# A change to a kernel

A Trainium2 kernel in raw Bass. Each change is traced through the code before it is run; then its result is given, and at the end why.

## The inputs

The reference program's inputs, by name, type and shape:

~~~text
x: float32 [32, 112, 256]
ctx_1024: float32 [32, 375, 256]
mask_BxS2_bk1: bool [32, 375]
L0_attn_q_a: float32 [16, 256, 64]
L0_attn_q_b: float32 [16, 64, 16]
L0_attn_k_a: float32 [16, 256, 64]
L0_attn_k_b: float32 [16, 64, 16]
L0_attn_v_w: float32 [256, 256]
L0_attn_v_b: float32 [256]
L0_attn_o_w: float32 [256, 256]
L0_attn_o_b: float32 [256]
L0_xattn_Wq: float32 [256, 512]
L0_xattn_Wkv: float32 [256, 1024]
L0_xattn_Wo: float32 [512, 256]
L0_xattn_ln_x_g: float32 [256]
L0_xattn_ln_x_b: float32 [256]
L0_xattn_ln_l_g: float32 [256]
L0_xattn_ln_l_b: float32 [256]
L0_xattn_ln_o_g: float32 [256]
L0_xattn_ln_o_b: float32 [256]
L0_ffn_router_w: float32 [256, 8]
L0_ffn_router_b: float32 [8]
L0_ffn_W1: float32 [8, 256, 128]
L0_ffn_b1: float32 [8, 128]
L0_ffn_W2: float32 [8, 128, 256]
L0_ffn_b2: float32 [8, 256]
L1_attn_W_DQ: float32 [256, 64]
L1_attn_W_UQ: float32 [64, 256]
L1_attn_W_QR: float32 [64, 128]
L1_attn_W_DKV: float32 [256, 64]
L1_attn_W_UK: float32 [64, 256]
L1_attn_W_UV: float32 [64, 256]
L1_attn_W_KR: float32 [256, 8]
L1_attn_W_O: float32 [256, 256]
L1_xattn_Wq: float32 [256, 256]
L1_xattn_Wk: float32 [256, 256]
L1_xattn_Wv: float32 [256, 256]
L1_xattn_Wo: float32 [256, 256]
L1_xattn_bo: float32 [256]
L1_ffn_wq: float32 [256, 256]
L1_ffn_wk: float32 [256, 256]
L1_ffn_wv: float32 [256, 256]
L1_ffn_wp: float32 [256, 256]
L1_ffn_wo: float32 [256, 256]
L1_ffn_ln1_g: float32 [256]
L1_ffn_ln1_b: float32 [256]
L1_ffn_ln2_g: float32 [256]
L1_ffn_ln2_b: float32 [256]
L1_ffn_sel_w: float32 [256, 32]
L1_ffn_keys: float32 [32, 256, 128]
L1_ffn_values: float32 [32, 128, 256]
~~~

## The kernel

This version passes the check below. Parts that the changes do not touch are left out, as marked.

~~~python
from contextlib import ExitStack
import numpy as np
import concourse.bass as bass
from concourse import mybir
F32 = mybir.dt.float32
U8 = mybir.dt.uint8
ACT = mybir.ActivationFunctionType
ALU = mybir.AluOpType
AX_X = mybir.AxisListType.X
P = 128
T = 112
D = 256
# ... lines 13 to 15 left out
SLOT = 32
# ... lines 17 to 22 left out
XH, XD = 8, 64
# ... lines 24 to 38 left out
CAUSAL_W = CONST["keep1T"][0]
# ... lines 40 to 47 left out
for _name, _width in (("earlier", T), ("upto", E1), ("slot0", E1), ("reply", 4 * K1), ("step", TOKENS // P), ("tile", PADDED), ("limit", TILES)):
# ... lines 49 to 51 left out
E0, K0 = 8, 2
# ... lines 53 to 118 left out
    def __init__(self, eng, sem, once=None):
        self.eng, self.sem, self.once = eng, sem, once
# ... lines 121 to 136 left out
    def link(self, ins):
        self.eng.wait_ge(self.sem, self.inc(ins))
# ... lines 139 to 142 left out
def over(eng, n, body, chain=None):
# ... lines 144 to 160 left out
def at_least(eng, sem, n):
    if not isinstance(n, int) or n > 0:
        eng.wait_ge(sem, n)
# ... lines 164 to 185 left out
def decoder(nc, t):
    NB = t["x"].shape[0]
    whole = ExitStack()
    with whole:
        def allocators(stack, tag):
            def sb(name, shape, dt=F32):
                return stack.enter_context(nc.sbuf_tensor(f"{tag}_{name}", shape, dt))
            def psum(name, shape=(P, 512)):
                return stack.enter_context(nc.psum_tensor(f"{tag}_{name}", list(shape), F32))
# ... lines 195 to 200 left out
            def sem(name):
                sems.append(nc.alloc_semaphore(f"{tag}_{name}"))
                return sems[-1]
            return sb, psum, sem
        sb, _, _ = allocators(whole, "g")
        X = sb("residual", [P, NB, D])
        C = sb("constants", [P, CONST_W])
        half = sb("minus_half", [P, 4])
        def const(name, parts=P):
            at, width = CONST[name]
            return C[0:parts, at:at + width]
        G = dict(NB=NB, X=X, constants=C, const=const, half=half, alloc=allocators, t=t)
        with ExitStack() as layer1:
# ... lines 214 to 220 left out
            W1, ahead = layer1_weights(nc, G, layer1)
            with ExitStack() as ffn:
                M = first_weights(nc, G, ffn, W1)
# ... lines 224 to 238 left out
def load_layer0(nc, G, stack, background):
    t, NB = G["t"], G["NB"]
    sb, _, sem = G["alloc"](stack, "w0")
# ... lines 242 to 260 left out
    with ExitStack() as own:
        sbt, psum, sem = G["alloc"](own, "p0")
        low = {n: (sbt(f"{n}a", [P, H // 2, D]), sbt(f"{n}b", [P, H // 2, 2 * HD])) for n in ("q", "k")}
        bank = [psum(f"bank{i}") for i in range(4)]
# ... lines 265 to 278 left out
        def _(act):
# ... lines 280 to 284 left out
            loads = [(G["constants"][:, 0:CAUSAL_W], t["constants"][:, 0:CAUSAL_W]),
# ... lines 286 to 335 left out
def frames(eng, NB, body, chain=None, ahead=AHEAD, behind=BEHIND, turns=2, unroll=None):
# ... lines 337 to 354 left out
def attention(nc, G, stack, cfg):
    NB, const = G["NB"], G["const"]
    plan = cfg.plan
    U = plan.units
    sb, psum, sem = G["alloc"](stack, cfg.tag)
# ... lines 360 to 404 left out
        chain = Chain(pool, pool_chain)
# ... lines 406 to 440 left out
    def _(act):
        cfg.act_start(act)
        def body(e, par):
            for s in range(U):
# ... lines 445 to 450 left out
                if unit(e, s, cfg.exp_lag):
# ... lines 452 to 458 left out
                    for h in range(nh):
                        cols = slice(h * wk, (h + 1) * wk)
                        ins = nc.scalar.activation(probs[u % 2][0:T, cols], src[0:T, cols], ACT.Exp, scale=cfg.scale,
                                                   bias=minus_top[0:T, u % 2, h:h + 1],
# ... lines 463 to 474 left out
        chain = Chain(dve, dve_chain, once=dve_once)
# ... lines 476 to 512 left out
        self.grouped, self.until, self.NB = grouped, until, NB
# ... lines 514 to 525 left out
def stream(nc, G, stack, cfg):
    NB, plan = G["NB"], cfg.plan
    sb, psum, sem = G["alloc"](stack, cfg.tag)
# ... lines 529 to 532 left out
    cfg.psum = psum
# ... lines 534 to 568 left out
        chain = Chain(dve, dve_chain, once=dve_once)
# ... lines 570 to 584 left out
        self.X, self.const = G["X"], G["const"]
        self.NB = G["NB"]
# ... lines 587 to 596 left out
    def allocate_norm(self, sb, sem, tag=""):
# ... lines 598 to 605 left out
        self.nc.gpsimd.tensor_tensor(n.rstd[0:T, :], n.var[0:T, :], self.G["half"][0:T, 0:1],
                                     ALU.pow).then_inc(n.rstd_ready, 1)
# ... lines 608 to 612 left out
        bank = ring.claim(pe, c, e)
# ... lines 614 to 674 left out
        bank = self.ring.claim(pe, c, body)
# ... lines 676 to 681 left out
        bank = self.ring.claim(pe, c, body)
# ... lines 683 to 690 left out
        bank = self.ring.claim(pe, c, body)
# ... lines 692 to 696 left out
        bank = self.ring.take(act, c, body)
        self.ring.freed(self.nc.scalar.activation(dst, src_of(bank), ACT.Copy), c)
class FirstDispatch:
    Q, SENT, ROOMS = 4, 28, 2
    GROUPED = ("gnorm", "gpow", "gscale", "gT0", "gT1", "route", "choose1", "rank", "choose2", "choose3")
    UNTIL = dict.fromkeys(("tag", "gcopy", "gs0", "gs1"), SENT)
    PE = ("gT0", "gT1", "route", "rank")
    ACT = ("gT0", "gT1", "route", "gcopy")
    DVE = ("gstats", "gnorm", "gscale", "route", "choose1", "choose2", "choose3", "tag")
    POOL = ("gpow", "gs0", "gs1")
    def __init__(self, nc, G, stack, M, W, W1):
        self.nc, self.G, self.M = nc, G, M
        sb, _, _ = G["alloc"](stack, "d0")
        Q, E, K, NB = self.Q, E0, K0, G["NB"]
# ... lines 711 to 714 left out
        self.gates = flat["rv"][:, 0:NB * E].rearrange("p (b e) -> p b e", e=E)
# ... lines 716 to 755 left out
    def room(self, b):
        return self.rows[0:T, K0 * (b % self.ROOMS):K0 * (b % self.ROOMS) + K0, :]
# ... lines 758 to 761 left out
            gp.tensor_tensor(self.rstd[0:T, :], self.var[0:T, :], self.G["half"][0:T, 0:self.Q], ALU.pow).then_inc(self.rstd_ready, 1)
# ... lines 763 to 775 left out
        nc, ring, phase, Q, E = self.nc, self.phase.ring, self.phase, self.Q, E0
        bank = ring.claim(pe, c, 0)
# ... lines 778 to 801 left out
        nc, phase, Q = self.nc, self.phase, self.Q
# ... lines 803 to 813 left out
    def dve(self, dve, name, b, c, chain):
        nc, ring, phase, Q, E, K = self.nc, self.phase.ring, self.phase, self.Q, E0, K0
        X, g = self.G["X"], b // Q
# ... lines 817 to 846 left out
        elif name == "choose1":
# ... lines 848 to 868 left out
            gates = self.gates[0:T, g * Q:(g + 1) * Q, :]
# ... lines 870 to 895 left out
class LatentAttention(Phase):
# ... lines 897 to 957 left out
            self.nc.gpsimd.tensor_tensor(self.crstd[0:CK, :], self.cvar[0:CK, :], self.G["half"][0:CK, 0:CC],
                                         ALU.pow).then_inc(self.crstd_ready, 1)
# ... lines 960 to 975 left out
    def pe(self, pe, name, b, par, c, body):
# ... lines 977 to 1016 left out
        elif name in ("s0", "s1", "s2", "s3"):
# ... lines 1018 to 1022 left out
            for i in range(2):
                half = slice(XD * i, XD * (i + 1))
# ... lines 1025 to 1036 left out
        elif name in ("heads0", "heads1"):
            bank = ring.claim(pe, c, body)
            half = int(name[5])
# ... lines 1040 to 1060 left out
    def act(self, act, name, b, par, c, body):
# ... lines 1062 to 1064 left out
        elif name in ("ctx0", "ctx1"):
            f = int(name[3])
            bank = ring.take(act, c, body)
            ring.freed(nc.scalar.activation(self.kv[:, f, 0:S2], bank[:, 0:S2], ACT.Identity,
                                            bias=W["lnx"][:, 1, f:f + 1], scale=W["lnx"][:, 0, f:f + 1]), c)
        elif name == "lat":
            bank = ring.take(act, c, body)
            for f in range(DC):
                ins = nc.scalar.activation(self.kv[:, f, S2:S2 + T], bank[:, f * T:(f + 1) * T], ACT.Identity,
                                           bias=W["lnl"][:, 1, f:f + 1], scale=W["lnl"][:, 0, f:f + 1])
            ring.freed(ins, c)
        elif name in ("q0", "q1"):
            half = slice(2 * int(name[1]), 2 * int(name[1]) + 2)
# ... lines 1078 to 1089 left out
        elif name in ("s0", "s1", "s2", "s3"):
            m = int(name[1])
            act.wait_ge(self.tops_ready, b * 4 + m + 1)
            for i in range(2):
                u = 2 * m + i
                nc.scalar.activation(self.probs[u % 6][0:T, :], self.held[m % 2][0:T, i, :], ACT.Exp, scale=self.scale,
                                     bias=self.minus_top[0:T, m % 2, i:i + 1],
# ... lines 1097 to 1101 left out
    def arrived(self, eng):
        eng.wait_ge(self.W["cross"]["loaded"], 16 * len(self.W["cross"]["loads"]))
# ... lines 1104 to 1112 left out
    def dve(self, dve, name, b, par, c, body, chain):
        nc, ring, X = self.nc, self.ring, self.X
# ... lines 1115 to 1117 left out
        elif name == "stats":
            self.norm_stats(self.norm, X[0:T, b, :], chain)
            dve.wait_ge(self.ctx_loaded[par], loads(b, par))
# ... lines 1121 to 1128 left out
        elif name in ("s0", "s1", "s2", "s3"):
            m = int(name[1])
            if m == 0:
                dve.wait_ge(self.mask_loaded[par], loads(b, par))
# ... lines 1133 to 1159 left out
        elif name in ("heads0", "heads1"):
            half = int(name[5])
# ... lines 1162 to 1183 left out
def load_context(W, G, sp, batches, before_reuse=None):
    def load(b, par, before=None):
# ... lines 1186 to 1189 left out
        sp.dma_start(W["mask"][par][0:T, :], G["t"]["mask"][b].partition_broadcast(T)).then_inc(W["mask_loaded"][par], 16)
# ... lines 1191 to 1200 left out
def loads(b, par):
# ... lines 1202 to 1211 left out
        bank = self.ring.claim(pe, c, body)
# ... lines 1213 to 1220 left out
        bank = self.ring.claim(pe, c, body)
# ... lines 1222 to 1227 left out
        bank = self.ring.claim(pe, c, body)
# ... lines 1229 to 1242 left out
        bank = self.ring.claim(pe, c, body)
# ... lines 1244 to 1249 left out
        bank = self.ring.claim(pe, c, body)
# ... lines 1251 to 1257 left out
        bank = self.ring.claim(pe, c, body)
# ... lines 1259 to 1271 left out
        bank = ring.take(dve, c, body)
# ... lines 1273 to 1278 left out
        bank = self.ring.take(dve, c, body)
        self.ring.freed(self.nc.vector.tensor_tensor(self.X[0:T, b, :], bank[0:T, 0:D], self.X[0:T, b, :], ALU.add), c)
class CausalAttention(Streamed):
# ... lines 1282 to 1303 left out
    def sync(self, sp):
# ... lines 1305 to 1315 left out
        sp.dma_start(slots[E0 * REGION:E0 * REGION + P, :], empty[:, :]).then_inc(self.G["emptied0"], 16)
    def soon_arrived(self, eng):
        eng.wait_ge(self.W["soon"]["loaded"], 16 * len(self.W["soon"]["loads"]))
# ... lines 1319 to 1356 left out
    def act(self, act, name, b, par, c, body):
# ... lines 1358 to 1381 left out
        elif name == "onT":
# ... lines 1383 to 1386 left out
            for f in range(DC):
                ins = nc.scalar.activation(self.normedT[:, f, :], bank[:, f * T:(f + 1) * T], ACT.Identity,
                                           bias=self.W["vb"][:, f:f + 1])
            ring.freed(ins, c)
    def dve(self, dve, name, b, par, c, body, chain):
        nc, ring, X = self.nc, self.ring, self.X
# ... lines 1393 to 1396 left out
        elif name == "scale":
            self.reuse(dve, "xT", b)
            self.norm_scale(dve, self.norm, b, self.xn[0:T, :], X[0:T, b, :]).then_inc(self.xn_ready, 1)
# ... lines 1400 to 1402 left out
        elif name == "bias":
            nc.vector.tensor_tensor(X[0:T, b, :], X[0:T, b, :], self.W["ob"][0:T, :], ALU.add).then_inc(self.x_biased, 1)
        elif name == "bound":
            dve.wait_ge(self.scored, b + 1)
            at_least(dve, self.exped, b)
            nc.vector.scalar_tensor_tensor(
                self.held[0:T, :, :].rearrange("t (j i) k -> t j (i k)", j=HS),
                self.scores[0:T, :].rearrange("t (j c) -> t j c", c=512)[:, :, 0:4 * T], -BIG,
                bc(self.const("keep0", T), 1, HS), ALU.max, ALU.min).then_inc(self.bounded, 1)
# ... lines 1412 to 1423 left out
class RotaryAttention(Streamed):
# ... lines 1425 to 1445 left out
    def sync(self, sp):
# ... lines 1447 to 1449 left out
        sp.wait_ge(late["loaded"], 16 * len(late["loads"]))
# ... lines 1451 to 1531 left out
    def dve(self, dve, name, b, par, c, body, chain):
        nc, ring, X, const = self.nc, self.ring, self.X, self.const
        if name == "stats":
            self.norm_stats(self.norm, X[0:T, b, :], chain)
        elif name == "scale":
            self.reuse(dve, "xT", b)
            self.norm_scale(dve, self.norm, b, self.xn[0:T, :], X[0:T, b, :]).then_inc(self.xn_ready, 1)
# ... lines 1539 to 1541 left out
        elif name == "bound":
            dve.wait_ge(self.scored, b + 1)
            at_least(dve, self.exped, b)
            nc.vector.scalar_tensor_tensor(self.clipped[0:T, :, :],
                                           self.scores[0:T, :].rearrange("t (a c) -> t a c", c=512)[:, :, 0:HG * T], -80.0,
                                           bc(const("keep1T", T), 1, HS), ALU.max, ALU.min).then_inc(self.clipped_ready, 1)
# ... lines 1548 to 1569 left out
class ContextAttention(Streamed):
# ... lines 1571 to 1602 left out
        NB, ctx = self.NB, self.G["t"]["ctx_1024"]
# ... lines 1604 to 1632 left out
    def set_up_tiles(self, pool):
        gp = self.nc.gpsimd
        for i in range(self.plan.turns):
            gp.tensor_copy(self.slots[i][:, :, 0:S2], bc(bc(self.const("row16"), 1, HG)[:, :, 0], 2, S2)).then_inc(self.set_up, 1)
# ... lines 1637 to 1651 left out
    def pe(self, pe, name, b, par, c, body):
        nc, ring, W = self.nc, self.ring, self.W
        slots = self.slots[par]
        if name in ("g0", "g1", "g2", "g3", "h0", "h1", "h2", "h3"):
            g, half = int(name[1]), "gh".index(name[0])
# ... lines 1657 to 1665 left out
            ins.then_inc(self.scored[half], 1)
# ... lines 1667 to 1777 left out
    def bank_free(self, pe, name, b):
# ... lines 1779 to 1782 left out
        else:
# ... lines 1784 to 1786 left out
            for half in range(2):
                pe.wait_ge(self.maxed[half], min(n, self.NB * HG) if isinstance(b, int) else n)
    def dve(self, dve, name, b, par, c, body, chain):
        nc, ring, X, const = self.nc, self.ring, self.X, self.const
        if name == "stats":
            self.norm_stats(self.norm, X[0:T, b, :], chain)
        elif name == "scale":
            self.reuse(dve, "xT", b)
            self.norm_scale(dve, self.norm, b, self.xn[0:T, :], X[0:T, b, :]).then_inc(self.xn_ready, 1)
            nc.vector.tensor_tensor(X[0:T, b, :], X[0:T, b, :], self.W["cb"][0:T, :], ALU.add).then_inc(self.x_biased, 1)
        elif name in ("g0", "g1", "g2", "g3", "h0", "h1", "h2", "h3"):
            g, half = int(name[1]), "gh".index(name[0])
            dve.wait_ge(self.scored[half], b * HG + g + 1)
            nc.vector.tensor_reduce(self.top[0:T, g, 2 * half:2 * half + 2],
                                    self.scores[0:T, 1024 * half:1024 * (half + 1)].rearrange("t (a c) -> t a c", c=512)[:, :, 0:S2],
                                    AX_X, ALU.max).then_inc(self.maxed[half], 1)
            if name == "h3":
                if isinstance(b, int) and b == 0:
                    dve.wait_ge(self.set_up, 3 * self.plan.turns + 1)
                for half in range(2):
                    dve.wait_ge(self.maxed[half], b * HG + HG)
# ... lines 1808 to 1835 left out
class Dispatch:
    Q, CHOSEN, SENT, ROOMS = 4, 28, 24, 3
    GROUPED = ("gnorm", "gpow", "gscale", "gT0", "gT1", "route", "choose1", "rank", "choose2", "choose3")
    UNTIL = {**dict.fromkeys(GROUPED + ("gstats",), CHOSEN), **dict.fromkeys(("tag", "gcopy", "gs0", "gs1", "gs2", "gs3"), SENT)}
    PE = ("gT0", "gT1", "route", "rank")
    ACT = ("gT0", "gT1", "route", "gcopy")
    DVE = ("gstats", "gnorm", "gscale", "choose1", "choose2", "choose3", "tag")
# ... lines 1843 to 1845 left out
        sb, _, _ = G["alloc"](layer1, "d2")
        Q, E, t = self.Q, E1, G["t"]
# ... lines 1848 to 1860 left out
        self.loads = [(self.flat["wp"][:, 0:TABLE_W - CONST_W], t["constants"][:, CONST_W:TABLE_W]),
                      (self.route[:], t["L1_ffn_sel_w"].rearrange("(c p) e -> p c e", p=P))]
# ... lines 1863 to 1867 left out
        Q = self.Q
# ... lines 1869 to 1879 left out
    def sync(self, sp):
        for dst, src in self.loads:
            sp.dma_start(dst, src).then_inc(self.loaded, 16)
        sp.wait_ge(self.loaded, 16 * len(self.loads))
    def arrived(self, eng):
        eng.wait_ge(self.loaded, 16 * len(self.loads))
# ... lines 1886 to 1894 left out
    def room(self, b):
        return self.rows[0:T, K1 * (b % self.ROOMS):K1 * (b % self.ROOMS) + K1, :]
    def pool(self, pool, name, b):
        gp = self.nc.gpsimd
        if name == "gpow":
            pool.wait_ge(self.var_ready, b // 4 + 1)
            gp.tensor_tensor(self.rstd[0:T, :], self.var[0:T, :], self.G["half"][0:T, 0:self.Q], ALU.pow).then_inc(self.rstd_ready, 1)
        else:
# ... lines 1903 to 1908 left out
            gp.indirect_dma_start(self.G["slots"][:, :], bass.IndirectOffsetOnAxis(self.slot_of[0:T, b, k:k + 1], 0),
                                  self.room(b)[:, k, :], None).then_inc(self.sent[b % self.ROOMS], 16)
# ... lines 1911 to 1914 left out
        nc, ring, phase, Q, E = self.nc, self.phase.ring, self.phase, self.Q, E1
        bank = ring.claim(pe, c, 0)
# ... lines 1917 to 1934 left out
            nc.tensor.matmul(bank[0:T, 0:Q * E], self.part("earlier", T), self.more[g % 2][0:T, :, :].rearrange("t q e -> t (q e)"),
                             start=True, stop=False)
# ... lines 1937 to 1939 left out
    def act(self, act, name, b, c):
        nc, ring, Q = self.nc, self.phase.ring, self.Q
# ... lines 1942 to 1954 left out
        elif name == "gcopy":
            self.landed(act, b)
            act.wait_ge(self.xn_ready, g + 1)
            nc.scalar.activation(self.room(b)[:, :, 0:D], bc(self.xn[b % 8][0:T, :], 1, K1), ACT.Copy).then_inc(self.copied, 1)
    def dve(self, dve, name, b, c, chain):
        nc, ring, phase, Q, E, K = self.nc, self.phase.ring, self.phase, self.Q, E1, K1
        S, g = self.G["S2"], b // Q
# ... lines 1962 to 2030 left out
class RelativeAttention(Streamed):
# ... lines 2032 to 2058 left out
        self.bias = [sb(f"bias{i}", [P, 2, 4, 2 * T]) for i in range(N)]
# ... lines 2060 to 2110 left out
            gp.tensor_tensor(self.rstd2[0:T, :], self.square[0:T, :], self.G["half"][0:T, 0:1],
                             ALU.pow).then_inc(self.rstd2_ready, 1)
# ... lines 2113 to 2153 left out
                    ins = nc.tensor.matmul(self.scores[0:T, at:at + RPW], self.q[par][rows, p, f, :], W["pT"][rows, f, :],
                                           start=True, stop=True)
# ... lines 2156 to 2168 left out
    def act(self, act, name, b, par, c, body):
        nc, ring = self.nc, self.ring
        if name == "xT":
            ln = self.W["rln"]
            bank = ring.take(act, c, body)
            for f in range(DC):
                ins = nc.scalar.activation(self.xT[par][:, f, :], bank[:, f * T:(f + 1) * T], ACT.Identity,
                                           bias=ln[:, 1, f:f + 1], scale=ln[:, 0, f:f + 1])
# ... lines 2177 to 2184 left out
        elif name in ("copy0", "copy1"):
# ... lines 2186 to 2188 left out
            nc.scalar.activation(self.by_position[0:T, f, :, :].rearrange("t (j p) r -> t j (p r)", p=2),
                                 self.scores[0:T, :].rearrange("t (j c) -> t j c", c=512)[:, :, 0:2 * RPW],
                                 ACT.Copy).then_inc(self.positioned[f], 1)
# ... lines 2192 to 2203 left out
    def dve(self, dve, name, b, par, c, body, chain):
        nc, ring, X, S = self.nc, self.ring, self.X, self.G["S2"]
        if name == "stats":
            self.norm_stats(self.norm, X[0:T, b, :], chain)
        elif name == "scale":
            chain.link(self.norm_scale(dve, self.norm, b, S[0:T, b, :], X[0:T, b, :]))
# ... lines 2210 to 2216 left out
        elif name == "q":
            bank = ring.take(dve, c, body)
            for p in range(2):
                ins = nc.vector.tensor_scalar(self.q[par][:, p, :, :].rearrange("p f t -> p (f t)"), bank[:, 0:DC * T],
                                              self.const("parity")[:, p:p + 1], None, ALU.mult)
            ring.freed(ins, c)
        elif name == "add":
# ... lines 2224 to 2227 left out
            nc.vector.tensor_tensor(self.biased[0:T, :, :].rearrange("t (j f p) k -> t j f (p k)", j=4, f=2),
                                    self.scores[0:T, :].rearrange("t (j c) -> t j c", c=512)[:, :, 0:4 * T].rearrange("t j (f k) -> t j f k", f=2),
                                    self.bias[par][0:T, :, :, :].rearrange("t f j k -> t j f k"), ALU.add).then_inc(self.added, 1)
# ... lines 2231 to 2244 left out
def layer1_weights(nc, G, stack):
    t = G["t"]
    sb, _, sem = G["alloc"](stack, "w1")
    W = dict(ac=sb("ac", [P, DC, P]), akr=sb("akr", [P, DC, P]), aq=sb("aq", [P, H * SLOT]),
             akc=sb("akc", [P, H * SLOT]), av=sb("av", [P, D]), ao=sb("ao", [P, DC, D]),
             cq=sb("cq", [P, DC, D]), ck=sb("ck", [P, DC, D]), cv=sb("cv", [P, DC, D]), co=sb("co", [P, DC, D]), cb=sb("cb", [P, D]),
             rq=sb("rq", [P, DC, D]), rk=sb("rk", [P, DC, D]), rv=sb("rv", [P, DC, D]), ro=sb("ro", [P, DC, D]),
             rln=sb("rln", [P, 2, DC]), pT=sb("pT", [P, DC, RPW]), wp=sb("wp", [P, DC, D]))
    R = 64
    rows = lambda name: t[name].rearrange("(c p) n -> p c n", p=P)
    loads = [(W["ac"][:, :, 0:R], rows("L1_attn_W_DQ")), (W["ac"][:, :, R:2 * R], rows("L1_attn_W_DKV")),
             (W["cv"][:], rows("x_vT")),
             (W["wp"][:], rows("L1_ffn_wp")), (W["ao"][:], rows("L1_attn_W_O"))] + columns(W["rln"], t["L1_ffn_ln1_g"], t["L1_ffn_ln1_b"])
    W["late"] = dict(loads=[(W[n][:], rows(f"L1_ffn_w{n[1]}")) for n in ("rq", "rk", "rv", "ro")], loaded=sem("late"))
    heads = lambda tile, a, b: tile[a:b, :].rearrange("p (h s) -> p h s", s=SLOT)
# ... lines 2260 to 2263 left out
    W["late"]["loads"].append((W["cb"][:], t["L1_xattn_bo"].partition_broadcast(P)))
    for name, source in (("cq", "x_qT"), ("ck", "x_kT")):
        for f in range(DC):
            for c in range(DC):
                for half in range(2):
                    at = c * P + 64 * half
                    src = t[source][f * P:(f + 1) * P, c * P:(c + 1) * P].rearrange("p (h i d) -> p h i d", i=2, d=8)
                    slots.append((W[name][:, f, at:at + 64].rearrange("p (h d) -> p h d", d=8), src[:, :, half, :]))
    for a in range(HS):
        slots.append((W["akr"][:, :, SLOT * a + HD:SLOT * a + HD + 8], rows("L1_attn_W_KR")))
    return W, dict(loads=loads + slots, zero=[W[n] for n in ("akr", "aq", "akc", "av")],
                   zeroed=sem("zeroed"), loaded=sem("loaded"))
def run_attention(nc, G, kind, W):
    with ExitStack() as stack:
        (stream if isinstance(kind, type) and issubclass(kind, (Streamed, LatentAttention)) else attention)(nc, G, stack, kind(nc, G, W))
# ... lines 2279 to 2290 stand in the diff
    return M
def columns(tile, gain, bias):
    return [(tile[:, i, c:c + 1], v.rearrange("(c p a) -> c p a", p=P, a=1)[c])
            for i, v in enumerate((gain, bias)) for c in range(DC)]
def first_experts(nc, G, M, W1, ahead):
    NB, X, const = G["NB"], G["X"], G["const"]
    E, K, Q, R, N = E0, K0, 4, 8, 6
    there = G["first"]
    LAST = NB // Q - 1
    assert there.SENT == LAST * Q
    slots, replies, spare = G["slots0"], G["replies0"], E * REGION
    weights, b2, part = M["weights"], M["b2"], there.part
    with ExitStack() as stack:
        sb, psum, sem = G["alloc"](stack, "m0")
        final = sb("final", [P, Q * K, D + 2])
        rows = sb("rows", [P, 2 * R, D + 2])
# ... lines 2307 to 2321 stand in the diff
        tile_turned, tile_ready, expert_ready = sem("tile_turned"), sem("tile_ready"), sem("expert_ready")
        hidden_full, hidden_ready, answered = sem("hidden_full"), sem("hidden_ready"), sem("answered")
        reply_ready, reply_listed = sem("reply_ready"), sem("reply_listed")
        gathered, added, positions = [sem(f"gathered{i}") for i in range(N)], sem("added"), sem("positions")
        chain_sem = sem("chain")
        block = stack.enter_context(nc.Block())
        @block.sync
        def _(sp):
# ... lines 2330 to 2343 left out
            for i in range(NB // 2):
                g = i % N
                at_least(sp, added, i - (N - 1))
                sp.dma_start(pairs[0:T, g, :, :],
# ... lines 2348 to 2353 stand in the diff
                for k in range(K):
                    pool.indirect_dma_start(slots[:, :], bass.IndirectOffsetOnAxis(there.slot_of[0:T, there.SENT + i, k:k + 1], 0),
                                            final[0:T, K * i + k, :], None).then_inc(sent, 16)
            for j in range(TILES0):
                pool.wait_ge(reply_ready, j + 1)
                pool.indirect_dma_start(replies[:, :], bass.IndirectOffsetOnAxis(reply_of[:, j:j + 1], 0),
                                        rows[:, R + j % R, 0:D], None).then_inc(replied[j % R], 16)
        @block.tensor
# ... lines 2362 to 2380 stand in the diff
            pe.wait_ge(tiled, 1)
            nc.tensor.matmul(bank[3][0:E, 0:1], part("upto0", E), tiles, start=True, stop=True).then_inc(ended, 1)
            gates_to_rows(2)
            bias(1)
            pe.wait_ge(listed, 1)
            nc.tensor.matmul(bank[2][0:1, 0:PADDED0], ones[0:E, 0:1], passed, start=True, stop=True).then_inc(placed, 1)
            nc.tensor.matmul(bank[3][0:1, 0:PADDED0], weight, passed, start=True, stop=True).then_inc(placed, 1)
            for g in range(2, NB // Q):
                if g + 1 < NB // Q:
                    gates_to_rows(g + 1)
                bias(g)
            def turn(j):
                pe.wait_ge(loaded[j % R], 16 * (j // R + 1))
                at_least(pe, tile_ready, j - 1)
                for f in range(DC):
                    ins = nc.tensor.transpose(bank[4 + j % 2][:, f * P:(f + 1) * P], rows[:, j % R, f * P:(f + 1) * P], const("ident"))
                ins.then_inc(tile_turned, 1)
# ... lines 2398 to 2404 left out
                ins.then_inc(hidden_full, 1)
            def down(j):
                pe.wait_ge(hidden_ready, j + 1)
# ... lines 2408 to 2417 stand in the diff
                    turn(j + 2)
                if j + 1 < TILES0:
                    up(j + 1)
                down(j)
            for later in (ahead, G["tables"]):
                pe.wait_ge(later["loaded"], 16 * len(later["loads"]))
            pos = const("pe").rearrange("p (f r) -> p f r", f=DC)
            for g in range(DC):
                for f in range(DC):
                    ins = nc.tensor.matmul(bank[2 + g][:, 0:RPW], W1["wp"][:, f, g * P:(g + 1) * P], pos[:, f, :],
                                           start=(f == 0), stop=(f == DC - 1))
                ins.then_inc(positions, 1)
        @block.scalar
# ... lines 2431 to 2438 stand in the diff
            for g in range(NB // Q):
                gates_rows(g)
            def hide(j):
                act.wait_ge(hidden_full, j + 1)
                at_least(act, answered, j - 1)
                nc.scalar.activation(hidden[j % 2][:, :], bank[6 + j % 2][:, 0:P], ACT.Gelu,
                                     bias=expert[j % 3][:, 2 * D:2 * D + 1]).then_inc(hidden_ready, 1)
            def reply(j):
# ... lines 2447 to 2449 left out
                nc.scalar.activation(rows[:, R + j % R, 0:D], bank[j % 2][:, 0:D], ACT.Copy,
# ... lines 2451 to 2454 left out
                    hide(j + 1)
                reply(j)
        @block.vector
# ... lines 2458 to 2472 stand in the diff
            chain.link(nc.vector.tensor_reduce(tiles, steps, AX_X, ALU.add))
            nc.vector.tensor_scalar(weight, tiles, -float(P), float(REGION), ALU.mult, ALU.add).then_inc(tiled, 1)
            add_bias(0)
            dve.wait_ge(ended, 1)
            chain.link(nc.vector.tensor_copy(ends, bank[3][0:E, 0:1]))
            nc.vector.tensor_scalar(passed, part("tile0", E), ends, None, ALU.is_ge).then_inc(listed, 1)
            add_bias(1)
            dve.wait_ge(placed, 2)
            nc.vector.tensor_scalar(table[0:1, 0, :], bank[2][0:1, 0:PADDED0], float(E - 1), None, ALU.min).then_inc(tabled, 1)
            chain.link(nc.vector.scalar_tensor_tensor(place, part("tile0", 1), float(P), bank[3][0:1, 0:PADDED0], ALU.mult, ALU.add))
# ... lines 2483 to 2488 stand in the diff
                at_least(dve, answered, j - 2)
                nc.vector.tensor_copy(expert[j % 3][:, :],
                                      weights[:, bass.ds(which, 1), :].rearrange("p e n -> p (e n)")).then_inc(expert_ready, 1)
# ... lines 2492 to 2500 left out
                        table[0:1, 0, j:j + R], engines=(mybir.EngineType.DVE,), min_val=0, max_val=E - 1,
                        skip_runtime_bounds_check_because="the table's entries are bounded where they are written")
                bring(j, experts)
# ... lines 2504 to 2510 stand in the diff
                chain.link(nc.vector.tensor_tensor(view, view, pairs[0:T, i % N, :, 0:D], ALU.add))
                nc.vector.tensor_tensor(view, view, pairs[0:T, i % N, :, D:2 * D], ALU.add).then_inc(added, 1)
def routed_experts(nc, G, layer1, W1):
    t, NB, X, S, const = G["t"], G["NB"], G["X"], G["S2"], G["const"]
    E, K, Q = E1, K1, 4
    there = G["dispatch"]
    LAST = NB // Q - 1
    NH, ROOM = (NB - there.SENT) // 2, 3
    assert there.CHOSEN == LAST * Q and there.SENT == there.CHOSEN - Q
    R = 12
    slots, replies, spare = G["slots"], G["replies"], E * REGION
    with ExitStack() as stack:
        sb, psum, sem = G["alloc"](stack, "m1")
        weights, route, ln = sb("weights", [P, E, 512]), there.route, there.ln
# ... lines 2525 to 2530 left out
        slot_of, reply_of = there.slot_of, sb("reply_of", [P, TILES], mybir.dt.int32)
        table = sb("table", [P, 2, PADDED], mybir.dt.int32)
        flat = {n: W1[n][:].rearrange("p c n -> p (c n)") for n in ("rq", "rk", "rv", "ro", "wp", "co", "ao")}
        quarter = lambda n, i: flat[n][:, i * Q * E:(i + 1) * Q * E].rearrange("p (q e) -> p q e", e=E)
        score, more, equal, run = (quarter("rq", i) for i in range(4))
        again, held, taken = quarter("rk", 0), there.held, quarter("rk", 3)
# ... lines 2537 to 2540 left out
        expert = [W1["aq"], W1["akc"], sb("expert2", [P, 512])]
        tileT = [W1[n][:].rearrange("p c n -> p (c n)")[:, 0:D] for n in ("cq", "ck")]
        hidden = [W1["cv"][:, i, 0:P] for i in range(2)]
        part = there.part
        bank = [psum(f"bank{i}") for i in range(8)]
# ... lines 2546 to 2556 left out
        chain_sem, once = sem("chain"), sem("once")
# ... lines 2558 to 2565 left out
        def room(h):
            return 8 * (h % ROOM)
        @block.sync
        def _(sp):
            for c in range(DC):
                sp.dma_start(weights[:, :, c * P:(c + 1) * P], keys[c]).then_inc(larges_loaded, 16)
            sp.dma_start(weights[:, :, DC * P:512], t["L1_ffn_values"].rearrange("e f d -> f e d")).then_inc(larges_loaded, 16)
# ... lines 2573 to 2592 left out
        def _(pool):
# ... lines 2594 to 2597 left out
            def power():
                pool.wait_ge(var_ready, 1)
                nc.gpsimd.tensor_tensor(rstd[0:T, :], var[0:T, :], G["half"][0:T, 0:Q], ALU.pow).then_inc(rstd_ready, 1)
            def send(h):
                pool.wait_ge(copied, h + 1)
                pool.wait_ge(tagged, h + 1)
                for i in range(2):
                    for k in range(K):
                        pool.indirect_dma_start(slots[:, :], bass.IndirectOffsetOnAxis(slot_of[0:T, there.SENT + 2 * h + i, k:k + 1], 0),
                                                rows[0:T, room(h) + 4 * i + k, :], None).then_inc(sent[h % ROOM], 16)
# ... lines 2608 to 2615 left out
        def _(pe):
            pe.wait_ge(restart_set, 3)
            pe.wait_ge(xn_ready, 1)
            for f in range(DC):
                for i in range(Q):
                    ins = nc.tensor.transpose(bank[f][:, i * T:(i + 1) * T], xn[0:T, i, f * P:(f + 1) * P],
                                              const("ident", T)[:, 0:T])
# ... lines 2623 to 2630 left out
            nc.tensor.matmul(bank[3][0:T, 0:Q * E], part("earlier", T), more[0:T, :, :].rearrange("t q e -> t (q e)"),
                             start=True, stop=False)
# ... lines 2633 to 2644 left out
                    ins = nc.tensor.transpose(bank[4 + j % 2][:, f * P:(f + 1) * P], rows[:, j % R, f * P:(f + 1) * P], const("ident"))
# ... lines 2646 to 2669 left out
        def _(act):
# ... lines 2671 to 2702 left out
            for b in range(NB):
                act.wait_ge(added, b + 1)
                act.dma_start(t["out"][b], X[0:T, b, :]).then_inc(stored, 16)
            act.wait_ge(stored, 16 * NB)
        @block.vector
        def _(dve):
# ... lines 2709 to 2712 left out
            def add_stream(g):
                these = slice(g * Q, (g + 1) * Q)
                nc.vector.tensor_tensor(X[0:T, these, :], X[0:T, these, :], S[0:T, these, :], ALU.add).then_inc(summed, 1)
# ... lines 2716 to 2728 left out
            for h in (0, 1):
                i, gate = reply_rows(h)
                nc.vector.tensor_copy(gate, there.gate[0:T, i:i + 2, :].rearrange("t q k -> t (q k)")).then_inc(tagged, 1)
# ... lines 2732 to 2790 left out
            def bring(j, experts):
                which = experts[j % R]
                at_least(dve, answered, j - 2)
                nc.vector.tensor_copy(expert[j % 3][:],
                                      weights[:, bass.ds(which, 1), :].rearrange("p e n -> p (e n)")).then_inc(expert_ready, 1)
# ... lines 2796 to 2811 left out
            for b in range(NB):
# ... lines 2813 to 2816 left out
                nc.vector.tensor_tensor(X[0:T, b, :], X[0:T, b, :], groups[:, g, D:2 * D], ALU.add).then_inc(added, 1)
# ... lines 2818 to 2843 left out
~~~

## The check

Each version is built for the chip and then run in the instruction-level simulator with its race detector on. The run must end, and the outputs must be finite and agree with the reference within bounds. A version can fail by a data race, a semaphore race, a deadlock, NaN or inf, wrong values, a read of memory that it has not written, or a refusal by the build. The simulator fills memory that was never written with NaN and refuses most reads of bytes that still belong to an earlier tile.

## Change 1, to the kernel above

~~~diff
--- before.py
+++ after.py
@@ -2279,12 +2279,12 @@
 def first_weights(nc, G, stack, W1):
     t = G["t"]
     sb, _, sem = G["alloc"](stack, "e0")
-    b2 = W1["pT"][:].rearrange("p c r -> p (c r)")[0:E0, 0:D]
+    b2 = W1["pT"][:].rearrange("p c r -> p (c r)")[:, 0:D]
     M = dict(weights=sb("weights", [P, E0, 2 * D + 1]), route=sb("route", [P, DC, E0]), rb=sb("rb", [P, E0]),
              b1=sb("b1", [P, E0]), b2=b2)
     loads = [(M["route"][:], t["L0_ffn_router_w"].rearrange("(c p) e -> p c e", p=P)),
-             (M["rb"][:], t["L0_ffn_router_b"].partition_broadcast(P)), (b2, t["L0_ffn_b2"]),
-             (M["b1"][:], t["b1T"])]
+             (M["rb"][:], t["L0_ffn_router_b"].partition_broadcast(P)), (M["b1"][:], t["b1T"])]
+    loads += [(b2[SLOT * i:SLOT * i + E0, :], t["L0_ffn_b2"]) for i in range(4)]
     loads += [(M["weights"][:, :, c * P:(c + 1) * P], t["L0_ffn_W1"].rearrange("e (c p) f -> c p e f", p=P)[c]) for c in range(DC)]
     loads.append((M["weights"][:, :, D:2 * D], t["L0_ffn_W2"].rearrange("e f d -> f e d")))
     M["everything"] = dict(loads=loads, zero=[], loaded=sem("everything"))
@@ -2307,15 +2307,19 @@
         pairs = sb("pairs", [P, N, 2, K * D])
         expert = [sb(f"expert{i}", [P, 2 * D + 1]) for i in range(3)]
         tileT, hidden = [sb(f"tileT{i}", [P, D]) for i in range(2)], [sb(f"hidden{i}", [P, P]) for i in range(2)]
-        gatesT = [sb(f"gatesT{i}", [P, Q * T]) for i in range(2)]
+        spread = sb("spread", [P, NB, SLOT])
+        gatesT = [sb(f"gatesT{i}", [P, T]) for i in range(2)]
         reply_of = sb("reply_of", [P, TILES0], mybir.dt.int32)
         table = sb("table", [P, 2, PADDED0], mybir.dt.int32)
         small, ones = there.small, there.ones
         steps, tiles, weight, ends, counts = small[0:E, 0:28], small[0:E, 28:29], small[0:E, 29:30], small[0:E, 30:31], small[0:E, 31:32]
         passed, place = small[0:E, 32:32 + PADDED0], small[0:1, 96:96 + PADDED0]
-        bank = [psum(f"bank{i}") for i in range(8)]
+        four = psum("four", (P, 4 * 512))
+        bank = [psum(f"bank{i}") for i in range(4)] + [four[:, 512 * i:512 * (i + 1)] for i in range(4)]
+        biases = four[0:T, :].rearrange("t (q c) -> t q c", c=512)
         copied, tagged, sent = sem("copied"), sem("tagged"), sem("sent")
         counted, tiled, ended, listed, placed, tabled = (sem(n) for n in ("counted", "tiled", "ended", "listed", "placed", "tabled"))
+        gates_zeroed, gates_spread = sem("gates_zeroed"), sem("gates_spread")
         gates_turned, gates_ready = sem("gates_turned"), sem("gates_ready")
         bias_ready, bias_added = sem("bias_ready"), sem("bias_added")
         loaded, replied = [sem(f"loaded{i}") for i in range(R)], [sem(f"replied{i}") for i in range(R)]
@@ -2348,6 +2352,7 @@
                              replies[2 * i * T * K:2 * (i + 1) * T * K, :].rearrange("(b t k) d -> t b (k d)", b=2, k=K)).then_inc(gathered[g], 16)
         @block.gpsimd
         def _(pool):
+            pool.memset(spread[:, :, :], 0.0).then_inc(gates_zeroed, 1)
             pool.wait_ge(tagged, 1)
             for i in range(Q):
                 pool.wait_ge(copied, i + 1)
@@ -2362,19 +2367,18 @@
         def _(pe):
             def gates_to_rows(g):
                 at_least(pe, gates_ready, g - 1)
-                for i in range(Q):
-                    ins = nc.tensor.transpose(bank[4 + g % 2][0:E, i * T:(i + 1) * T], there.gates[0:T, g * Q + i, :],
-                                              const("ident", T)[:, 0:T])
-                ins.then_inc(gates_turned, 1)
+                nc.tensor.transpose(bank[g % 2][:, 0:T], spread[0:T, g * Q:(g + 1) * Q, :].rearrange("t q e -> t (q e)"),
+                                    const("ident", T)[:, 0:T]).then_inc(gates_turned, 1)
             def bias(g):
                 pe.wait_ge(gates_ready, g + 1)
-                for h in range(2):
-                    at_least(pe, bias_added, 2 * (g - 1) + h + 1)
-                    for i in (2 * h, 2 * h + 1):
-                        ins = nc.tensor.matmul(bank[6 + h][0:T, (i - 2 * h) * D:(i - 2 * h + 1) * D], gatesT[g % 2][0:E, i * T:(i + 1) * T],
-                                               b2, start=True, stop=True)
-                    ins.then_inc(bias_ready, 1)
+                at_least(pe, bias_added, g - 1)
+                for i in range(Q):
+                    group = slice(SLOT * i, SLOT * i + E)
+                    ins = nc.tensor.matmul(biases[:, i, (g % 2) * D:(g % 2 + 1) * D], gatesT[g % 2][group, :], b2[group, :],
+                                           start=True, stop=True)
+                ins.then_inc(bias_ready, 1)
             nc.tensor.matmul(bank[2][0:E, 0:1], there.held[(LAST + 1) % 2][0:T, 0, :], ones[0:T, 0:1], start=True, stop=True).then_inc(counted, 1)
+            pe.wait_ge(gates_spread, 1)
             gates_to_rows(0)
             gates_to_rows(1)
             bias(0)
@@ -2408,10 +2412,9 @@
                 at_least(pe, reply_ready, j - 1)
                 nc.tensor.matmul(bank[j % 2][:, 0:D], hidden[j % 2][:, :], expert[j % 3][:, D:2 * D],
                                  start=True, stop=True).then_inc(answered, 1)
-            pe.wait_ge(gates_ready, NB // Q)
+            pe.wait_ge(bias_added, NB // Q)
             turn(0)
             turn(1)
-            pe.wait_ge(bias_added, NB // 2)
             up(0)
             for j in range(TILES0):
                 if j + 2 < TILES0:
@@ -2431,8 +2434,8 @@
         def _(act):
             def gates_rows(g):
                 act.wait_ge(gates_turned, g + 1)
-                at_least(act, bias_ready, 2 * (g - 1))
-                nc.scalar.activation(gatesT[g % 2][0:E, :], bank[4 + g % 2][0:E, 0:Q * T], ACT.Copy).then_inc(gates_ready, 1)
+                at_least(act, bias_ready, g - 1)
+                nc.scalar.activation(gatesT[g % 2][:, :], bank[g % 2][:, 0:T], ACT.Copy).then_inc(gates_ready, 1)
             for i in range(Q):
                 nc.scalar.activation(final[0:T, K * i:K * (i + 1), 0:D], bc(there.xn[LAST % 2 * 4 + i][0:T, :], 1, K),
                                      ACT.Copy).then_inc(copied, 1)
@@ -2458,15 +2461,14 @@
         def _(dve):
             chain = Chain(dve, chain_sem)
             chain.start(0)
-            chain.link(nc.vector.tensor_copy(weights[:, :, 2 * D], M["b1"][:, :]))
             nc.vector.tensor_reduce(final[0:T, :, D + 1], there.match[0:T].rearrange("t q k e -> t (q k) e"), AX_X, ALU.add)
             nc.vector.tensor_scalar(final[0:T, :, D], part("reply0", T), float(there.SENT * T * K), None, ALU.add).then_inc(tagged, 1)
             def add_bias(g):
-                for h in range(2):
-                    i = g * Q + 2 * h
-                    dve.wait_ge(bias_ready, 2 * g + h + 1)
-                    nc.vector.tensor_tensor(X[0:T, i:i + 2, :], bank[6 + h][0:T, :].rearrange("t (q d) -> t q d", q=2), X[0:T, i:i + 2, :],
-                                            ALU.add).then_inc(bias_added, 1)
+                these = X[0:T, g * Q:(g + 1) * Q, :]
+                dve.wait_ge(bias_ready, g + 1)
+                nc.vector.tensor_tensor(these, biases[:, :, (g % 2) * D:(g % 2 + 1) * D], these, ALU.add).then_inc(bias_added, 1)
+            dve.wait_ge(gates_zeroed, 1)
+            nc.vector.tensor_copy(spread[0:T, :, 0:E], there.gates[0:T, :, :]).then_inc(gates_spread, 1)
             dve.wait_ge(counted, 1)
             chain.link(nc.vector.tensor_copy(counts, bank[2][0:E, 0:1]))
             chain.link(nc.vector.tensor_scalar(steps, part("step0", E), counts, None, ALU.is_lt))
@@ -2483,6 +2485,7 @@
             nc.vector.tensor_scalar(table[0:1, 1, :], place, float(spare), None, ALU.min).then_inc(tabled, 1)
             for g in range(2, NB // Q):
                 add_bias(g)
+            chain.link(nc.vector.tensor_copy(weights[:, :, 2 * D], M["b1"][:, :]))
             dve.wait_ge(tabled, 2)
             def bring(j, experts):
                 which = experts[j % R]
@@ -2504,7 +2507,7 @@
             for g in range(DC):
                 dve.wait_ge(positions, g + 1)
                 nc.vector.tensor_copy(W1["pT"][:, g, :], bank[2 + g][:, 0:RPW])
-            dve.wait_ge(bias_added, NB // 2)
+            dve.wait_ge(bias_added, NB // Q)
             for i in range(NB // 2):
                 dve.wait_ge(gathered[i % N], 16 * (i // N + 1))
                 view = X[0:T, 2 * i:2 * i + 2, :]
~~~

### Trace

1. Hunks in order.
 - `first_weights`: `b2` widens from partitions 0:8 to all 128 of `W1["pT"]`; four DMAs put `L0_ffn_b2` at partitions 0, 32, 64, 96.
 - Buffers: `spread` [128, NB, 32] is new; `gatesT` shrinks to [128, T]; one PSUM tensor `four` stands for banks 4 to 7; `biases` is a view of it; `gates_zeroed` and `gates_spread` are new.
 - Pool: a memset of `spread`.
 - PE: one transpose per group into `bank[g % 2]`; four bias matmuls into `biases[:, i, (g % 2) * D:...]`; new waits on `bias_added`; one wait moves ahead of `turn(0)`.
 - ACT: `gates_rows` reads `bank[g % 2]` and waits `bias_ready` at g - 1.
 - DVE: the `b1` copy moves later; `add_bias` becomes one instruction; a copy fills `spread`; the last wait becomes `NB // Q`.

2. Constants. `assert there.SENT == LAST * Q` with SENT = 28 and Q = 4 gives LAST = 7, so NB = 32 and NB // Q = 8 groups. Q * SLOT = 128, so one group of `spread` is exactly 128 columns wide and its transpose has 128 rows.

3. Space. `spread` takes 32 * 32 * 4 = 4096 B per partition. `gatesT` falls from 2 * 448 * 4 = 3584 B to 2 * 112 * 4 = 896 B. The net growth is 1408 B, and the total cannot be formed. PSUM: four single banks plus 2048 fp32 (8 KiB) come to 16 KiB, the whole PSUM as before.

4. Does every byte of `spread` that is read have a writer? The memset covers all of it and raises `gates_zeroed`. DVE waits `gates_zeroed` at 1, writes columns 0:8 of each slot from `there.gates[0:T, :, :]`, and raises `gates_spread`. PE has `pe.wait_ge(gates_spread, 1)` before `gates_to_rows(0)`. The chain Pool, DVE, PE covers zeros and gates alike. Closed.

5. Does `b2` have its rows? The matmul reads `b2[group, :]` with group = 32i to 32i + 7, the rows that the DMAs load. The load list is counted by its length wherever a printed wait uses such a list; the wait for `everything` itself is left out. Both matmul operands begin at partition 32i (0, 32, 64, 96), which are legal row positions, with K = 8, M = 112, N = 256. The remaining `pT` rows are unread here, and the final copy into `pT` waits `positions`, which PE raises after all its bias matmuls.

6. Transpose shapes. The input is [112, 128], the identity [112, 112], the output `bank[g % 2][:, 0:T]` is [128, 112] fp32, inside one bank. ACT copies it to `gatesT` [128, 112].
 Reuse of `bank[g % 2]`: `gates_to_rows(g)` waits `gates_ready` at g - 1, so copy g - 2 has finished. For g = 2 that is 1, for g = 7 it is 6. PE in bank 0 and ACT in bank 1 at once is harmless.
 Reuse of `gatesT[g % 2]`: ACT waits `bias_ready` at g - 1, and `bias_ready` now rises once per group, so `bias(g - 2)` is done. Closed.

7. Row tiles. The four bias matmuls use row strips 0, 32, 64, 96 and may overlap. Query: do two strips meet in one bank? Matmul i writes `biases[:, i, ...]`, bank 4 + i, in every group, so each bank always has the same strip. Closed. A single `ins.then_inc(bias_ready, 1)` on the last matmul suffices, since the Trainium skill's tensor-engine page says matmuls complete in program order.

8. Double buffering of the bias banks. `biases` has 512 columns per bank. Group g writes columns 0:256 for even g and 256:512 for odd g of all four banks 4 to 7. The reader is `add_bias(g)`, one DVE instruction over `biases[:, :, (g % 2) * D:(g % 2 + 1) * D]`, touching all four banks. The writer's guard is `at_least(pe, bias_added, g - 1)`.
 - g = 0 and 1: `at_least` drops n of -1 and 0, so nothing is waited for.
 - g = 2: bias_added at 1, so `add_bias(0)` is done and `add_bias(1)` may not be.
 - g = 7: bias_added at 6, so `add_bias(5)` is done and `add_bias(6)` may not be.
 By bytes this is sound: group g overwrites only what g - 2 left, and that has been read. By bank it is not: `bias(g)` may write banks 4 to 7 while `add_bias(g - 1)` reads the other halves of them, partitions 0 to 111 on both sides. The removed guard `at_least(pe, bias_added, 2 * (g - 1) + h + 1)` did wait for group g - 1 in that bank.

9. Is there some other order between `add_bias(0)` and `bias(1)`? DVE sequence: steps, `tiles`, the `weight` op raising `tiled`, `add_bias(0)`, wait `ended`. PE sequence: `bias(0)`, wait `tiled`, the `ended` matmul, `gates_to_rows(2)`, `bias(1)`. PE passes `tiled` before `add_bias(0)` needs to have started. `gates_to_rows(2)` waits `gates_ready` at 1 and `bias(1)` waits it at 2, both raised by ACT, whose waits on the way are on `gates_turned`. None hangs on `bias_added`. So `bias(1)` is unordered with `add_bias(0)`, and both are released by roughly the same event, `tiled`.
 For `bias(2)` against `add_bias(1)`: DVE raises `listed` and goes into `add_bias(1)`; PE after `listed` does two `placed` matmuls, `gates_to_rows(3)` and `bias(2)`, which needs only bias_added at 1. Unordered again. In the loop from g = 2 nothing but `bias_added` at g - 1 holds PE back, so the overlap recurs in the middle (`bias(4)` with `add_bias(3)`) and at the end (`bias(7)` with `add_bias(6)`).

10. Do distinct columns excuse it? The Trainium skill's PSUM page says a TensorE write and a VectorE read in one bank and 32-partition quadrant collide even at disjoint columns, raising an error without arbitration, and that the guard must be by bank and quadrant. `start=True` clears only written-bits, not the other half's data, so the values in themselves would be right; the fault is the conflict.

11. Remaining PE waits. `pe.wait_ge(bias_added, NB // Q)` waits 8, and eight `add_bias` calls raise it to 8: groups 0, 1, then 2 to 7. It stands before `turn(0)`, which writes bank 4, so the tile phase is clean. `down(0)` writes bank 0 after all gate copies, because each `bias` waits for its `gates_ready`. The final DVE wait of 8 is met. No cycle: `add_bias(0)` needs `bias(0)`, which needs only the spread, transpose and copy.

12. The moved `b1` copy. It now comes after the last `add_bias` and before the first `bring`, with its `chain.link` kept, so the experts copied from `weights` have the column. Before it only PE, DVE and ACT bias work happens, none of which reads column 2D. Closed.

13. Operand legality. `add_bias` has one PSUM and one SBUF input, both starting at partition 0; one instruction may read several banks. The Pool memset touches SBUF only. The AP slices of `four` stay inside single banks for each matmul. Nothing for the build to refuse is printed.

14. Weighing. Data flow, counts and shapes hold. The one fault is bank sharing between PE's `bias(g)` and DVE's `add_bias(g - 1)`, unordered for every g from 1 and first met at g = 1. The overlap in time is possible rather than forced, but a detector that works from missing order needs no exact overlap. The expectation is a PSUM bank conflict; the way to a pass would be a detector that compares only bytes.

Verdict before the run: it fails with a data race (chance of passing: 17 in 100).

### Result

The version failed with a data race.

~~~text
PsumBankConflict: PSUM bank conflict (core 0): DVE READ(m0_four) and the earlier PE WRITE(m0_four) both use PSUM bank 0, partitions 0-31, and nothing orders them: the earlier instruction is PE instruction #5818 and engine DVE is only synchronized with PE instructions through #5815.
Prior Instruction I-14485 :  PE Matmult wait:S[m0_gates_ready]>=2 out=[dt.float32@m0_four_set+256:[[2048, 112], [1, 256]]] in=[dt.float32@w1_pT_set:[[448, 8], [1, 256]], dt.float32@m0_gatesT1_set:[[112, 8], [1, 112]]] start_tensor_calc=True stop_tensor_calc=True tile_size=(32, 128) tile_position=(0, 0) 
Current Instruction I-15769 : DVE TensorTensor wait:S[m0_bias_ready]>=1 out=[dt.float32@g_residual_set:[[8192, 112], [1, 1024]]] in=[dt.float32@m0_four_set:[[2048, 112], [512, 4], [1, 256]], dt.float32@g_residual_set:[[8192, 112], [1, 1024]]] op=AluOpType.add  update:S[m0_bias_added]++1
~~~

## Trying a fix

Steps 8 to 10 found it: PE #5818, writing m0_four+256 after m0_gates_ready>=2, is `bias(1)`; the DVE read awaiting m0_bias_ready>=1 is `add_bias(0)`. The repair must make every `bias(g)` wait for g completed additions, because both column halves share each bank.

~~~diff
--- before.py
+++ after.py
@@ -2372,5 +2372,5 @@
             def bias(g):
                 pe.wait_ge(gates_ready, g + 1)
-                at_least(pe, bias_added, g - 1)
+                at_least(pe, bias_added, g)
                 for i in range(Q):
                     group = slice(SLOT * i, SLOT * i + E)
~~~

The wait now places `add_bias(g - 1)` before every write of `bias(g)`, in all four banks. No cycle appears: `ended` precedes `bias(1)`, both `placed` matmuls precede `bias(2)`, and later additions need only their own `bias_ready`. Counts and space stay unchanged. The remaining risk is a later fault hidden by the first, perhaps in the left-out uses of the shared tensor `four`; the printed waits before the tile phase make that unlikely. Chance of passing: 90 in 100.

The patched version passed the check.

The pass confirms that waiting for `bias_added` at g orders the shared banks and brings no deadlock; the patched version was not run on a chip. The patch cures the fault. It gives up the overlap of `bias(g)` with `add_bias(g - 1)` that alternating column halves offered, and the original's overlap across its two banks. So the "must" above is too strong: splitting `biases` and `add_bias` into two pairs of banks, with a wait for each pair and each bank still written from one row strip only, is another place to mend.

## Why change 1 failed

The rule is the Trainium skill's PSUM page: guard by bank and quadrant, not by address. Before the change, `2 * (g - 1) + h + 1` made PE wait until `add_bias(g - 1)` had read the very bank that half h of `bias(g)` writes.

On a chip the run would go wrong whenever the two overlap in time: the page measures collisions at disjoint columns, with error 1004 and wrong reads (not run here).

The trace in hindsight. Steps 8 to 10 decided it, and their finding holds.

Step 8's "banks 4 to 7" are list indices; the message gives PSUM bank 0 for the start of `four`, which the code allocates first.

Step 9's "nothing but `bias_added` at g - 1 holds PE back" is false: `gates_ready` at g + 1 holds it too, as it does `bias(2)`, at 3. That wait leads to ACT and PE, so the finding stands.

Step 12's "only PE, DVE and ACT bias work happens" is false: DVE's `steps`, `passed` and `table` work also precedes it, and Pool's sends may.

The result settles step 14's doubt: missing order sufficed. Step 5 rested on the left-out `everything` wait.

To carry over. When a change lets two engines share a PSUM bank, as a double buffer by column halves does, recount each wait against the other engine's last access to that bank and quadrant, not to the bytes: two engines in one bank and quadrant at the same time collide even at disjoint columns.
